# A change to a kernel

A Trainium2 kernel in Tile for eight cores. Each change is traced through the code before it is run; then its result is given, and at the end why.

## The kernel

This version passes the check below. Lines that stand in the diff are not repeated here, as marked.

~~~python
import concourse.bass as bass
from concourse import mybir
from concourse.libnrt import PhysicalAddress
from concourse.replica_groups import (
    get_dma_mask_from_physical,
    logical_to_physical_core_id,
)
BF = mybir.dt.bfloat16
F32 = mybir.dt.float32
AF = mybir.ActivationFunctionType
OP = mybir.AluOpType
AX = mybir.AxisListType
POOL = mybir.EngineType.Pool
SP = mybir.EngineType.SP
def input_shard_spec():
    eight = ("core_a", "core_b", "hbm")
    return {"x": (eight, None, None), "cond_128": (eight, None)}
def kernel(tc, ins, outs):
    nc = tc.nc
    out = outs[0]
    out_rows = out[:, :, :].flatten_outer_dims()
    with (
        tc.sbuf_pool(name="const", bufs=1) as cp,
        tc.sbuf_pool(name="work", bufs=2) as wp,
        tc.psum_pool(name="psum", bufs=6) as pp,
        tc.psum_pool(name="pacc", bufs=1) as pa,
    ):
        def bank(name="ps"):
            return pp.tile([128, 512], F32, tag="ps", name=name)
        def bank16(name="ps16"):
            return pp.tile([128, 1024], BF, tag="ps", name=name)
        def sb(shape, dt, name):
            return cp.tile(shape, dt, name=name, tag=name)
        eT = sb([128, 4], BF, "eT")
        W0 = sb([128, 128], BF, "W0")
        W1 = sb([128, 128], BF, "W1")
        W2 = sb([128, 8], BF, "W2")
        b0 = sb([128, 1], BF, "b0")
# ... lines 39 to 90 stand in the diff
        nc.vector.memset(ones[:], 1.0)
# ... lines 92 to 124 stand in the diff
        ls = sb([128, 2, 8], F32, "ls")
        nc.vector.tensor_tensor(out=ls[:], in0=lgv, in1=mx[:].unsqueeze(2).to_broadcast([128, 2, 8]), op=OP.subtract)
        le = sb([128, 2, 8], F32, "le")
        nc.scalar.activation(le[:], ls[:], AF.Exp)
        lsum = sb([128, 2], F32, "lsum")
# ... lines 130 to 144 stand in the diff
        nc.vector.tensor_scalar(out=bvs[:], in0=bv[:], scalar1=0.0, scalar2=2.0, op0=OP.is_ge, op1=OP.mult)
        nc.vector.tensor_scalar(out=bvs[:], in0=bvs[:], scalar1=-1.0, scalar2=None, op0=OP.add)
        bva = sb([24, 1], F32, "bva")
        nc.vector.tensor_reduce(out=bva[:], in_=bv[:], axis=AX.X, op=OP.add, apply_absolute_value=True)
        bvab = sb([24, 128], F32, "bvab")
        nc.vector.tensor_copy(out=bvab[:], in_=bva[:].to_broadcast([24, 128]))
        al_ps = bank("al_ps")
        nc.tensor.matmul(al_ps[:, 0:12], lhsT=bvab[:], rhs=selh[:], start=True, stop=True)
        al = sb([128, 12], F32, "al")
        nc.vector.tensor_copy(out=al[:], in_=al_ps[:, 0:12])
        sg_ps = bank16("sg_ps")
        nc.tensor.transpose(sg_ps[:, 0:24], bvs[:], ident[0:24, 0:24])
        sgT = sb([128, 24], F32, "sgT")
        nc.vector.tensor_copy(out=sgT[:], in_=sg_ps[:, 0:24])
        alqk = sb([128, 4], F32, "alqk")
        nc.vector.scalar_tensor_tensor(out=alqk[:], in0=al[:, 0:4], scalar=0.125, in1=al[:, 4:8], op0=OP.mult, op1=OP.mult)
        sc = sb([128, 8], F32, "sc")
        nc.vector.tensor_tensor(out=sc[:], in0=sgT[:, 0:8], in1=sgT[:, 8:16], op=OP.mult)
        nc.vector.tensor_tensor(
            out=sc[:].rearrange("p (h c) -> p h c", c=2),
            in0=sc[:].rearrange("p (h c) -> p h c", c=2),
            in1=alqk[:].unsqueeze(2).to_broadcast([128, 4, 2]),
            op=OP.mult,
        )
        av = sb([128, 4], F32, "av")
        nc.vector.tensor_scalar(out=av[:], in0=al[:, 8:12], scalar1=0.5, scalar2=None, op0=OP.mult)
        cmh = sb([128, 4, 128], F32, "cmh")
        nc.gpsimd.tensor_tensor(
            out=cmh[:],
            in0=cm[:].unsqueeze(1).to_broadcast([128, 4, 128]),
            in1=av[:].unsqueeze(2).to_broadcast([128, 4, 128]),
            op=OP.mult,
        )
# ... lines 178 to 183 stand in the diff
            for c in range(8):
                nc.tensor.transpose(t_ps[:, 128 * c : 128 * c + 128], xs[p][:, 128 * c : 128 * c + 128], ident)
            nc.scalar.copy(out=xT[p][:].rearrange("p c t -> p (c t)"), in_=t_ps[:])
        wq_ps = bank16("wq_ps")
        for c in range(8):
            nc.tensor.transpose(wq_ps[:, 16 * c : 16 * c + 16], Wq[:, 128 * c : 128 * c + 128], ident[0:16, 0:16])
        WqT = sb([128, 128], BF, "WqT")
        nc.vector.tensor_copy(out=WqT[:], in_=wq_ps[:, 0:128])
        WqS = sb([128, 8, 9, 16], BF, "WqS")
        for g in range(3):
            s_ps = bank("s_ps")
            for kk in range(3):
                k = 3 * g + kk
                o = s_ps[:, 128 * kk : 128 * kk + 128]
                nc.tensor.matmul(o, lhsT=D[:, 132 - k : 260 - k], rhs=WqT[:], start=True, stop=(k == 4))
                if k < 4:
                    nc.tensor.matmul(o[:, 0:112], lhsT=D[:, 4 - k : 132 - k], rhs=WqT[:, 16:128], start=False, stop=True)
                elif k > 4:
                    nc.tensor.matmul(o[:, 16:128], lhsT=D[:, 260 - k : 388 - k], rhs=WqT[:, 0:112], start=False, stop=True)
            nc.scalar.copy(
                out=WqS[:, :, 3 * g : 3 * g + 3, :].rearrange("p c k r -> p k c r"),
                in_=s_ps[:, 0:384].rearrange("p (k c r) -> p k c r", k=3, c=8),
            )
        sq_ps = bank("sq_ps")
        for c in range(8):
            nc.tensor.matmul(sq_ps[0:1, 0:16], lhsT=onesc[:], rhs=WqT[:, 16 * c : 16 * c + 16], start=(c == 0), stop=(c == 7))
        sq = sb([1, 32], F32, "sq")
        nc.vector.memset(sq[:], 0.0)
        nc.vector.tensor_copy(out=sq[:, 0:16], in_=sq_ps[0:1, 0:16])
        P_ps = [pa.tile([128, 9, 16], F32, name=f"P_ps{p}", tag=f"P_ps{p}") for p in range(2)]
# ... lines 214 to 228 stand in the diff
        WE = sb([128, 9, 8, 16], BF, "WE")
        cwv = cw[:].rearrange("p (i k) -> p k i", k=9)
        for k in range(9):
            nc.gpsimd.tensor_tensor(
                out=WE[:, k, :, :],
                in0=cwv[:, k, :].unsqueeze(1).to_broadcast([128, 8, 16]),
                in1=gmask[:].unsqueeze(2).to_broadcast([128, 8, 16]),
                op=OP.mult,
            )
        Wb = sb([128, 9, 128], BF, "Wb")
        for g, ks in enumerate((range(0, 8), range(8, 9))):
            w_ps = bank16("w_ps")
            for j, k in enumerate(ks):
                nc.tensor.transpose(w_ps[:, 128 * j : 128 * j + 128], WE[:, k, :, :].rearrange("p j i -> p (j i)"), ident)
# ... lines 243 to 251 stand in the diff
            for cc in range(2):
# ... lines 253 to 412 stand in the diff
~~~

## The check

Each version is built for the chip and then run in the instruction-level simulator with its race detector on. The run must end, and the outputs must be finite and agree with the reference within bounds. A version can fail by a data race, a semaphore race, a deadlock, NaN or inf, wrong values, a read of memory that it has not written, or a refusal by the build. The simulator fills memory that was never written with NaN and refuses most reads of bytes that still belong to an earlier tile. Tile gives a tile its slot at its first write; tiles of one tag take their slots in the order in which the code first writes them, while other ready work may be reordered; a deadlock over slots is found when the kernel is built.

## Change 1, to the kernel above

~~~diff
--- before.py
+++ after.py
@@ -39,52 +39,55 @@
         b1 = sb([128, 1], BF, "b1")
         b2 = sb([1, 8], BF, "b2")
         xs = [sb([128, 1024], BF, f"xs{p}") for p in range(2)]
-        wk = sb([128, 4, 2, 64], BF, "wk")
-        bk = sb([8, 2, 64], BF, "bk")
+        wk = sb([128, 4, 64], BF, "wk")
+        bk = sb([8, 64], BF, "bk")
         bv = sb([24, 128], BF, "bv")
         sgv = sb([128, 1024], BF, "sgv")
         cw = sb([128, 144], BF, "cw")
         ccw = sb([64, 128], BF, "ccw")
         fs = sb([1, 64], BF, "fs")
         Wq = sb([16, 1024], BF, "Wq")
-        keys = sb([64, 2, 16], BF, "keys")
+        keys = sb([64, 16], BF, "keys")
         A = sb([128, 4, 1024], BF, "A")
         Bw = sb([128, 8, 512], BF, "Bw")
         x_rows = ins["x"][:, :, :].flatten_outer_dims()
+        warm = sb([128, 512], BF, "warm")
+        nc.vector.memset(warm[:], 0.0)
+        pre = sb([1, 1], F32, "pre")
+        nc.scalar.activation(pre[:], warm[0:1, 0:1], AF.Gelu)
+        w_ps = bank("warm_ps")
+        for _ in range(9):
+            nc.tensor.matmul(w_ps[:], lhsT=warm[:, 0:128], rhs=warm[:], start=True, stop=True)
         nc.sync.dma_start(out=eT[:], in_=ins["cond_128"][:, :].rearrange("b d -> d b"), allow_slow_non_contiguous=True)
-        nc.scalar.dma_start(out=W0[:], in_=ins["L0_cond_W0"][:, :])
+        nc.sync.dma_start(out=W0[:], in_=ins["L0_cond_W0"][:, :])
         nc.gpsimd.dma_start(out=b0[:], in_=ins["L0_cond_b0"][:].unsqueeze(1))
+        nc.gpsimd.dma_start(out=b1[:], in_=ins["L0_cond_b1"][:].unsqueeze(1))
         nc.sync.dma_start(out=W1[:], in_=ins["L0_cond_W1"][:, :])
-        nc.gpsimd.dma_start(out=b1[:], in_=ins["L0_cond_b1"][:].unsqueeze(1))
-        nc.scalar.dma_start(out=W2[:], in_=ins["L0_cond_W2"][:, :])
+        nc.sync.dma_start(out=wk[:], in_=ins["L0_cond_weight"][:, :, :, 0].rearrange("k o i -> (k o) i").rearrange("(c p) i -> p c i", p=128))
+        nc.sync.dma_start(out=W2[:], in_=ins["L0_cond_W2"][:, :])
+        nc.sync.dma_start(out=xs[0][:], in_=x_rows[0:128, :])
         nc.sync.dma_start(out=b2[:], in_=ins["L0_cond_b2"][:].unsqueeze(0))
-        for p in range(2):
-            nc.sync.dma_start(out=xs[p][:], in_=x_rows[128 * p : 128 * p + 128, :])
-        wkr = ins["L0_cond_weight"][:, :, :, 0].rearrange("k o i -> (k o) i").rearrange("(c p) i -> p c i", p=128)
-        for d in range(2):
-            nc.sync.dma_start(out=wk[:, :, d, :], in_=wkr)
-            nc.gpsimd.dma_start(out=bk[:, d, :], in_=ins["L0_cond_bias_k"][:, :])
         for j, n in enumerate("qkv"):
             nc.sync.dma_start(
                 out=bv[8 * j : 8 * j + 8, :],
                 in_=ins[f"L0_attn_bv_{n}"][:, :].rearrange("h (c f) -> (h c) f", f=128),
             )
+        nc.sync.dma_start(out=bk[:], in_=ins["L0_cond_bias_k"][:, :])
+        nc.sync.dma_start(out=sgv[:], in_=ins["L0_attn_bv_v"][:, :].flatten().unsqueeze(0).to_broadcast([128, 1024]))
+        nc.sync.dma_start(out=xs[1][:], in_=x_rows[128:256, :])
         nc.sync.dma_start(out=Wq[:], in_=ins["L0_ffn_Wq_w"][:, :])
         for d in range(2):
             nc.sync.dma_start(
                 out=cw[64 * d : 64 * d + 64, :],
                 in_=ins["L0_cond2_weight"][:, :, :].rearrange("o i k -> o (i k)"),
             )
-        vflat = ins["L0_attn_bv_v"][:, :].flatten().unsqueeze(0)
-        nc.gpsimd.dma_start(out=sgv[:], in_=vflat.to_broadcast([128, 1024]))
-        nc.gpsimd.dma_start(out=ccw[:], in_=ins["L0_cond2_c_weight"][:, :])
-        nc.gpsimd.dma_start(out=fs[:], in_=ins["fside_S_0"][:].unsqueeze(0))
-        for d in range(2):
-            nc.gpsimd.dma_start(out=keys[:, d, :], in_=ins["L0_ffn_keys"][:, :])
+        nc.sync.dma_start(out=ccw[:], in_=ins["L0_cond2_c_weight"][:, :])
         nc.sync.dma_start(out=A[:], in_=ins["L0_ffn_A_w"][:, :].rearrange("(c p) l -> p c l", p=128))
+        nc.sync.dma_start(out=fs[:], in_=ins["fside_S_0"][:].unsqueeze(0))
+        nc.sync.dma_start(out=keys[:], in_=ins["L0_ffn_keys"][:, :])
         nc.sync.dma_start(out=Bw[:], in_=ins["L0_ffn_B_w"][:, :].rearrange("(c p) n -> p c n", p=128))
         D = sb([128, 388], BF, "D")
-        nc.gpsimd.memset(D[:], 0.0)
+        nc.vector.memset(D[:], 0.0)
         nc.gpsimd.affine_select(out=D[:], in_=D[:], pattern=[[-1, 388]], compare_op=OP.not_equal, fill=1.0, base=128, channel_multiplier=1)
         ident = D[:, 128:256]
         ones = sb([1, 128], BF, "ones")
@@ -92,33 +95,33 @@
         onesc = sb([128, 1], BF, "onesc")
         nc.vector.memset(onesc[:], 1.0)
         blk = sb([128, 2], F32, "blk")
-        nc.gpsimd.memset(blk[:], 0.0)
-        nc.gpsimd.memset(blk[0:64, 0:1], 1.0)
-        nc.gpsimd.memset(blk[64:128, 1:2], 1.0)
+        nc.vector.memset(blk[:], 0.0)
+        nc.vector.memset(blk[0:64, 0:1], 1.0)
+        nc.vector.memset(blk[64:128, 1:2], 1.0)
+        selh = sb([24, 12], F32, "selh")
+        nc.vector.memset(selh[:], 1.0 / 256.0)
+        nc.gpsimd.affine_select(out=selh[:], in_=selh[:], pattern=[[-2, 12]], compare_op=OP.is_ge, fill=0.0, base=0, channel_multiplier=1)
+        nc.gpsimd.affine_select(out=selh[:], in_=selh[:], pattern=[[2, 12]], compare_op=OP.is_ge, fill=0.0, base=1, channel_multiplier=-1)
+        cm = sb([128, 128], F32, "cm")
+        nc.vector.memset(cm[:], 1.0)
+        nc.gpsimd.affine_select(out=cm[:], in_=cm[:], pattern=[[1, 128]], compare_op=OP.is_ge, fill=0.0, base=0, channel_multiplier=-1)
+        nc.vector.memset(cm[0:64, 64:128], 0.0)
         gmask = sb([128, 8], BF, "gmask")
-        nc.gpsimd.memset(gmask[:], 1.0)
+        nc.vector.memset(gmask[:], 1.0)
         nc.gpsimd.affine_select(out=gmask[:], in_=gmask[:], pattern=[[-16, 8]], compare_op=OP.is_ge, fill=0.0, base=0, channel_multiplier=1)
         nc.gpsimd.affine_select(out=gmask[:], in_=gmask[:], pattern=[[16, 8]], compare_op=OP.is_ge, fill=0.0, base=15, channel_multiplier=-1)
-        cm = sb([128, 128], F32, "cm")
-        nc.gpsimd.memset(cm[:], 1.0)
-        nc.gpsimd.affine_select(out=cm[:], in_=cm[:], pattern=[[1, 128]], compare_op=OP.is_ge, fill=0.0, base=0, channel_multiplier=-1)
-        nc.gpsimd.memset(cm[0:64, 64:128], 0.0)
-        selh = sb([24, 12], F32, "selh")
-        nc.gpsimd.memset(selh[:], 1.0 / 256.0)
-        nc.gpsimd.affine_select(out=selh[:], in_=selh[:], pattern=[[-2, 12]], compare_op=OP.is_ge, fill=0.0, base=0, channel_multiplier=1)
-        nc.gpsimd.affine_select(out=selh[:], in_=selh[:], pattern=[[2, 12]], compare_op=OP.is_ge, fill=0.0, base=1, channel_multiplier=-1)
         h1 = bank("h1")
         nc.tensor.matmul(h1[:, 0:4], lhsT=W0[:], rhs=eT[:], start=True, stop=True)
         h1T = sb([128, 4], BF, "h1T")
         nc.scalar.activation(h1T[:], h1[:, 0:4], AF.Gelu, bias=b0[:])
         h2 = bank("h2")
         nc.tensor.matmul(h2[:, 0:4], lhsT=W1[:], rhs=h1T[:], start=True, stop=True)
-        h2T = sb([128, 4, 64], BF, "h2T")
-        nc.scalar.activation(h2T[:], h2[:, 0:4].unsqueeze(2).to_broadcast([128, 4, 64]), AF.Gelu, bias=b1[:])
+        h2T = sb([128, 4], BF, "h2T")
+        nc.scalar.activation(h2T[:], h2[:, 0:4], AF.Gelu, bias=b1[:])
         lg = bank("lg")
         for p in range(2):
-            nc.tensor.matmul(lg[:, 8 * p : 8 * p + 8], lhsT=h2T[:, 2 * p : 2 * p + 2, :], rhs=W2[:], start=True, stop=False)
-            nc.tensor.matmul(lg[:, 8 * p : 8 * p + 8], lhsT=ones[:], rhs=b2[:], start=False, stop=True)
+            nc.tensor.matmul(lg[:, 8 * p : 8 * p + 8], lhsT=ones[:], rhs=b2[:], start=True, stop=False)
+            nc.tensor.matmul(lg[:, 8 * p : 8 * p + 8], lhsT=h2T[:, 2 * p : 2 * p + 2].unsqueeze(2).to_broadcast([128, 2, 64]), rhs=W2[:], start=False, stop=True)
         lgv = lg[:, 0:16].rearrange("q (p k) -> q p k", p=2)
         mx = sb([128, 2], F32, "mx")
         nc.vector.tensor_reduce(out=mx[:], in_=lgv, axis=AX.X, op=OP.max)
@@ -130,15 +133,15 @@
         nc.vector.tensor_reduce(out=lsum[:], in_=le[:], axis=AX.X, op=OP.add)
         lr = sb([128, 2], F32, "lr")
         nc.vector.reciprocal(lr[:], lsum[:])
-        att = sb([128, 2, 8], F32, "att")
-        nc.vector.tensor_tensor(out=att[:], in0=le[:], in1=lr[:].unsqueeze(2).to_broadcast([128, 2, 8]), op=OP.mult)
+        blr = sb([128, 2, 2], F32, "blr")
+        nc.vector.tensor_tensor(out=blr[:], in0=blk[:].unsqueeze(1).to_broadcast([128, 2, 2]), in1=lr[:].unsqueeze(2).to_broadcast([128, 2, 2]), op=OP.mult)
         wt_ps = bank16("wt_ps")
         for c in range(4):
-            nc.tensor.transpose(wt_ps[:, 128 * c : 128 * c + 128], wk[:, c, :, :].rearrange("p d i -> p (d i)"), ident)
+            nc.tensor.matmul(wt_ps[:, 128 * c : 128 * c + 128], lhsT=wk[:, c, :].unsqueeze(1).to_broadcast([128, 2, 64]), rhs=ident, is_transpose=True)
         WT = sb([128, 8, 64], BF, "WT")
         nc.vector.tensor_copy(out=WT[:].rearrange("p k o -> p (k o)"), in_=wt_ps[:, 0:512])
         bk_ps = bank16("bk_ps")
-        nc.tensor.transpose(bk_ps[:, 0:8], bk[:].rearrange("k d o -> k (d o)"), ident[0:8, 0:8])
+        nc.tensor.matmul(bk_ps[:, 0:8], lhsT=bk[:].unsqueeze(1).to_broadcast([8, 2, 64]), rhs=ident[0:8, 0:8], is_transpose=True)
         bkT = sb([128, 8], F32, "bkT")
         nc.vector.tensor_copy(out=bkT[:], in_=bk_ps[:, 0:8])
         bvs = sb([24, 128], BF, "bvs")
@@ -178,6 +181,139 @@
         sv = sb([128, 1024], BF, "sv")
         nc.vector.tensor_scalar(out=sv[:], in0=sgv[:], scalar1=0.0, scalar2=2.0, op0=OP.is_ge, op1=OP.mult)
         nc.vector.tensor_scalar(out=sv[:], in0=sv[:], scalar1=-1.0, scalar2=None, op0=OP.add)
+        def attention(p):
+            prod = wp.tile([128, 8, 64], F32, name="prod")
+            nc.vector.tensor_tensor(out=prod[:], in0=WT[:], in1=le[:, p, :].unsqueeze(2).to_broadcast([128, 8, 64]), op=OP.mult)
+            agg = wp.tile([128, 64], F32, name="agg")
+            nc.vector.tensor_reduce(out=agg[:], in_=prod[:].rearrange("p k o -> p o k"), axis=AX.X, op=OP.add)
+            ag = wp.tile([128, 2, 64], BF, name="ag")
+            nc.vector.tensor_tensor(out=ag[:], in0=agg[:].unsqueeze(1).to_broadcast([128, 2, 64]), in1=blr[:, p, :].unsqueeze(2).to_broadcast([128, 2, 64]), op=OP.mult)
+            abp = wp.tile([128, 8], F32, name="abp")
+            nc.vector.tensor_tensor(out=abp[:], in0=le[:, p, :], in1=bkT[:], op=OP.mult)
+            ab = wp.tile([128, 1], F32, name="ab")
+            nc.vector.tensor_reduce(out=ab[:], in_=abp[:], axis=AX.X, op=OP.add)
+            nc.vector.tensor_scalar(out=ab[:], in0=ab[:], scalar1=lr[:, p : p + 1], scalar2=None, op0=OP.mult)
+            abb = wp.tile([128, 128], BF, name="abb")
+            nc.vector.tensor_copy(out=abb[:], in_=ab[:].to_broadcast([128, 128]))
+            agf = ag[:].rearrange("p b o -> p (b o)")
+            cT = wp.tile([128, 8, 128], BF, name="cT")
+            cTw = wp.tile([128, 8, 128], BF, name="cTw")
+            for g in range(2):
+                c_ps = bank("c_ps")
+                nc.tensor.matmul(c_ps[:], lhsT=abb[:], rhs=ident.unsqueeze(1).to_broadcast([128, 4, 128]), start=True, stop=False)
+                for j in range(4):
+                    c = 4 * g + j
+                    nc.tensor.matmul(c_ps[:, 128 * j : 128 * j + 128], lhsT=xs[p][:, 128 * c : 128 * c + 128], rhs=agf, start=False, stop=(j == 3))
+                nc.scalar.copy(out=cT[:, 4 * g : 4 * g + 4, :].rearrange("p c t -> p (c t)"), in_=c_ps[:])
+                nc.vector.tensor_tensor(
+                    out=cTw[:, 4 * g : 4 * g + 4, :],
+                    in0=c_ps[:].rearrange("p (c t) -> p c t", c=4),
+                    in1=sc[:, 4 * g : 4 * g + 4].unsqueeze(2).to_broadcast([128, 4, 128]),
+                    op=OP.mult,
+                )
+            cv = wp.tile([128, 1024], BF, name="cv")
+            for g in range(2):
+                v_ps = bank("v_ps")
+                nc.tensor.matmul(v_ps[:], lhsT=agf, rhs=xs[p][:, 512 * g : 512 * g + 512], start=True, stop=True)
+                nc.vector.scalar_tensor_tensor(out=cv[:, 512 * g : 512 * g + 512], in0=v_ps[:], scalar=ab[:], in1=sv[:, 512 * g : 512 * g + 512], op0=OP.add, op1=OP.mult)
+            s_ps = bank("s_ps")
+            for h in range(4):
+                for j in range(2):
+                    nc.tensor.matmul(s_ps[:, 128 * h : 128 * h + 128], lhsT=cT[:, 2 * h + j, :], rhs=cTw[:, 2 * h + j, :], start=(j == 0), stop=(j == 1))
+            th = wp.tile([128, 512], F32, name="th")
+            nc.scalar.activation(th[:], s_ps[:], AF.Tanh)
+            at = wp.tile([128, 4, 128], BF, name="at")
+            nc.vector.scalar_tensor_tensor(out=at[:].rearrange("p h t -> p (h t)"), in0=th[:], scalar=1.0, in1=cmh[:].rearrange("p h t -> p (h t)"), op0=OP.add, op1=OP.mult)
+            x1 = wp.tile([128, 1032], BF, name="x1")
+            nc.gpsimd.memset(x1[:, 0:4], 0.0)
+            nc.gpsimd.memset(x1[:, 1028:1032], 0.0)
+            for g in range(2):
+                o_ps = bank("o_ps")
+                for hh in range(2):
+                    h = 2 * g + hh
+                    nc.tensor.matmul(o_ps[:, 256 * hh : 256 * hh + 256], lhsT=at[:, h, :], rhs=cv[:, 256 * h : 256 * h + 256], start=True, stop=True)
+                nc.vector.tensor_tensor(out=x1[:, 4 + 512 * g : 516 + 512 * g], in0=o_ps[:], in1=xs[p][:, 512 * g : 512 * g + 512], op=OP.add)
+            oT = wp.tile([128, 8, 128], BF, name="oT")
+            for g in range(2):
+                t_ps = bank("ot_ps")
+                for j in range(4):
+                    c = 4 * g + j
+                    nc.tensor.matmul(t_ps[:, 128 * j : 128 * j + 128], lhsT=cv[:, 128 * c : 128 * c + 128], rhs=at[:, c // 2, :], start=True, stop=True)
+                nc.scalar.copy(out=oT[:, 4 * g : 4 * g + 4, :].rearrange("p c t -> p (c t)"), in_=t_ps[:])
+            return x1, oT
+        def router(p, oT):
+            for c in range(8):
+                nc.tensor.matmul(P_ps[p][:].rearrange("p k r -> p (k r)"), lhsT=oT[:, c, :], rhs=WqS[:, c, :, :].rearrange("p k r -> p (k r)"), start=False, stop=(c == 7))
+            P2 = wp.tile([128, 9, 32], BF, name="P2")
+            nc.vector.tensor_copy(out=P2[:, :, 0:16], in_=P_ps[p][:])
+            nc.vector.tensor_tensor(out=P2[:, :, 16:32], in0=P_ps[p][:], in1=P2[:, :, 0:16], op=OP.subtract)
+            q_ps = bank("q_ps")
+            for k in range(9):
+                nc.tensor.matmul(q_ps[0:32, 0:128], lhsT=P2[:, k, :], rhs=Wb[:, k, :], start=(k == 0), stop=False)
+            nc.tensor.matmul(q_ps[0:32, 0:128], lhsT=sq[:], rhs=cb[0:1, 128 * p : 128 * p + 128], start=False, stop=True)
+            qT = wp.tile([32, 128], F32, name="qT")
+            nc.vector.tensor_copy(out=qT[:], in_=q_ps[0:32, 0:128])
+            r_ps = bank("r_ps")
+            nc.tensor.matmul(r_ps[:, 0:64], lhsT=qT[:], rhs=kT[:], start=True, stop=True)
+            rs = wp.tile([128, 64], F32, name="rs")
+            nc.vector.tensor_copy(out=rs[:], in_=r_ps[:, 0:64])
+            m1 = wp.tile([128, 8], F32, name="m1")
+            nc.vector.max(out=m1[:], in_=rs[:])
+            nm = wp.tile([128, 1], F32, name="nm")
+            nc.vector.tensor_scalar(out=nm[:], in0=m1[:, 0:1], scalar1=-1.0, scalar2=None, op0=OP.mult)
+            ex = wp.tile([128, 64], F32, name="ex")
+            nc.scalar.activation(ex[:], rs[:], AF.Exp, bias=nm[:])
+            rs2 = wp.tile([128, 64], F32, name="rs2")
+            nc.vector.match_replace(out=rs2[:], in_to_replace=m1[:], in_values=rs[:], imm_value=-3.0e38)
+            m2 = wp.tile([128, 8], F32, name="m2")
+            nc.vector.max(out=m2[:], in_=rs2[:])
+            rs3 = wp.tile([128, 64], F32, name="rs3")
+            nc.vector.match_replace(out=rs3[:], in_to_replace=m2[:], in_values=rs2[:], imm_value=-3.0e38)
+            gu = wp.tile([128, 64], F32, name="gu")
+            den = wp.tile([128, 1], F32, name="den")
+            nc.vector.scalar_tensor_tensor(out=gu[:], in0=rs3[:], scalar=-2.9e38, in1=ex[:], op0=OP.is_le, op1=OP.mult, accum_out=den[:])
+            rd = wp.tile([128, 1], F32, name="rd")
+            nc.vector.reciprocal(rd[:], den[:])
+            gt = wp.tile([128, 64], BF, name="gt")
+            nc.vector.tensor_scalar(out=gt[:], in0=gu[:], scalar1=rd[:], scalar2=2.0, op0=OP.mult, op1=OP.mult)
+            g_ps = bank("g_ps")
+            for n in range(4):
+                nc.tensor.matmul(g_ps[:, 128 * n : 128 * n + 128], lhsT=gt[:, 16 * n : 16 * n + 16].unsqueeze(2).to_broadcast([128, 16, 8]), rhs=ident, start=True, stop=True)
+            gT = wp.tile([128, 512], BF, name="gT")
+            nc.scalar.copy(out=gT[:], in_=g_ps[:])
+            return gT
+        def conv(p, x1):
+            yT = wp.tile([128, 8, 128], BF, name="yT")
+            for g in range(2):
+                y_ps = bank("y_ps")
+                for j in range(4):
+                    c = 4 * g + j
+                    for k in range(9):
+                        nc.tensor.matmul(y_ps[:, 128 * j : 128 * j + 128], lhsT=x1[:, 128 * c + k : 128 * c + k + 128], rhs=Wb[:, k, :], start=(k == 0), stop=(k == 8))
+                nc.vector.tensor_tensor(
+                    out=yT[:, 4 * g : 4 * g + 4, :],
+                    in0=y_ps[:].rearrange("p (c t) -> p c t", c=4),
+                    in1=cb[:, 128 * p : 128 * p + 128].unsqueeze(1).to_broadcast([128, 4, 128]),
+                    op=OP.add,
+                )
+            return yT
+        def experts(p, x1, yT, gT):
+            z_ps = bank("z_ps")
+            for n in range(4):
+                for c in range(8):
+                    nc.tensor.matmul(z_ps[:, 128 * n : 128 * n + 128], lhsT=AT[:, c, 128 * n : 128 * n + 128], rhs=yT[:, c, :], start=(c == 0), stop=(c == 7))
+            zg = wp.tile([128, 512], BF, name="zg")
+            for n in range(0, 4, 2):
+                nc.vector.tensor_tensor(out=zg[:, 128 * n : 128 * n + 256], in0=z_ps[:, 128 * n : 128 * n + 256], in1=gT[:, 128 * n : 128 * n + 256], op=OP.mult)
+            o_sb = wp.tile([128, 1024], BF, name="o_sb")
+            for g in range(2):
+                f_ps = bank("f_ps")
+                for n in range(4):
+                    nc.tensor.matmul(f_ps[:], lhsT=zg[:, 128 * n : 128 * n + 128], rhs=BT[:, n, 512 * g : 512 * g + 512], start=(n == 0), stop=(n == 3))
+                nc.vector.tensor_tensor(out=o_sb[:, 512 * g : 512 * g + 512], in0=f_ps[:], in1=x1[:, 4 + 512 * g : 516 + 512 * g], op=OP.add)
+            return o_sb
+        x1s, oTs, gTs, yTs, o_sbs = {}, {}, {}, {}, {}
+        x1s[0], oTs[0] = attention(0)
         xT = [sb([128, 8, 128], BF, f"xT{p}") for p in range(2)]
         for p in range(2):
             t_ps = bank16("t_ps")
@@ -214,15 +350,14 @@
         for p in range(2):
             for c in range(8):
                 nc.tensor.matmul(P_ps[p][:].rearrange("p k r -> p (k r)"), lhsT=xT[p][:, c, :], rhs=WqS[:, c, :, :].rearrange("p k r -> p (k r)"), start=(c == 0), stop=False)
+        x1s[1], oTs[1] = attention(1)
         cc_ps = bank16("cc_ps")
         nc.tensor.transpose(cc_ps[:, 0:64], ccw[:], ident[0:64, 0:64])
         ccwT = sb([128, 64], BF, "ccwT")
         nc.vector.tensor_copy(out=ccwT[:], in_=cc_ps[:, 0:64])
-        eTb = sb([128, 4, 128], BF, "eTb")
-        nc.gpsimd.tensor_copy(out=eTb[:], in_=eT[:].unsqueeze(2).to_broadcast([128, 4, 128]))
         cb_ps = bank("cb_ps")
         for b in range(4):
-            nc.tensor.matmul(cb_ps[:, 64 * b : 64 * b + 64], lhsT=eTb[:, b, :], rhs=ccwT[:], start=True, stop=False)
+            nc.tensor.matmul(cb_ps[:, 64 * b : 64 * b + 64], lhsT=eT[:, b : b + 1].to_broadcast([128, 128]), rhs=ccwT[:], start=True, stop=False)
             nc.tensor.matmul(cb_ps[:, 64 * b : 64 * b + 64], lhsT=ones[:], rhs=fs[:], start=False, stop=True)
         cb = sb([128, 256], F32, "cb")
         nc.vector.tensor_copy(out=cb[:], in_=cb_ps[:, 0:256])
@@ -243,9 +378,12 @@
             n = len(ks)
             nc.vector.tensor_copy(out=Wb[:, ks[0] : ks[0] + n, :].rearrange("p k o -> p (k o)"), in_=w_ps[:, 0 : 128 * n])
         k_ps = bank16("k_ps")
-        nc.tensor.transpose(k_ps[0:32, 0:64], keys[:].rearrange("e d r -> e (d r)"), ident[0:64, 0:64])
+        nc.tensor.matmul(k_ps[0:32, 0:64], lhsT=keys[:].unsqueeze(1).to_broadcast([64, 2, 16]), rhs=ident[0:64, 0:64], is_transpose=True)
         kT = sb([32, 64], F32, "kT")
         nc.vector.tensor_copy(out=kT[:], in_=k_ps[0:32, 0:64])
+        gTs[0] = router(0, oTs[0])
+        yTs[0] = conv(0, x1s[0])
+        gTs[1] = router(1, oTs[1])
         AT = sb([128, 8, 512], BF, "AT")
         for c in range(0, 8, 2):
             a_ps = bank16("a_ps")
@@ -253,160 +391,39 @@
                 for n in range(4):
                     nc.tensor.transpose(a_ps[:, 512 * cc + 128 * n : 512 * cc + 128 * n + 128], A[:, n, 128 * (c + cc) : 128 * (c + cc) + 128], ident)
             (nc.vector.tensor_copy if c % 4 else nc.scalar.copy)(out=AT[:, c : c + 2, :].rearrange("p c n -> p (c n)"), in_=a_ps[:])
+        yTs[1] = conv(1, x1s[1])
         BT = sb([128, 4, 1024], BF, "BT")
         for n in range(4):
             b_ps = bank16("b_ps")
             for c in range(8):
                 nc.tensor.transpose(b_ps[:, 128 * c : 128 * c + 128], Bw[:, c, 128 * n : 128 * n + 128], ident)
             (nc.vector.tensor_copy if n % 2 else nc.scalar.copy)(out=BT[:, n, :], in_=b_ps[:])
-        recv = cp.tile([128, 8, 2, 1024], BF, name="recv", tag="recv")
-        with tc.collective(replica_groups=[list(range(8))], shared_outs=[recv[:]], sems=2) as cc:
-            o_sbs = []
+        for p in range(2):
+            o_sbs[p] = experts(p, x1s[p], yTs[p], gTs[p])
+        recv = cp.tile([128, 2, 8, 1024], BF, name="recv", tag="recv")
+        masks = {r: get_dma_mask_from_physical(logical_to_physical_core_id(r, 0), logical_to_physical_core_id(0, 0)) for r in range(8)}
+        total = sum(bin(masks[r]).count("1") for r in range(1, 8))
+        orows = out_rows.rearrange("(r q) c -> q r c", q=256)
+        with tc.collective(replica_groups=[list(range(8))], shared_outs=[recv[:]], sems=4) as cc:
             for p in range(2):
-                prod = wp.tile([128, 8, 64], F32, name="prod")
-                nc.vector.tensor_tensor(out=prod[:], in0=WT[:], in1=att[:, p, :].unsqueeze(2).to_broadcast([128, 8, 64]), op=OP.mult)
-                agg = wp.tile([128, 64], F32, name="agg")
-                nc.vector.tensor_reduce(out=agg[:], in_=prod[:].rearrange("p k o -> p o k"), axis=AX.X, op=OP.add)
-                ag = wp.tile([128, 2, 64], BF, name="ag")
-                nc.vector.tensor_tensor(out=ag[:], in0=agg[:].unsqueeze(1).to_broadcast([128, 2, 64]), in1=blk[:].unsqueeze(2).to_broadcast([128, 2, 64]), op=OP.mult)
-                abp = wp.tile([128, 8], F32, name="abp")
-                nc.vector.tensor_tensor(out=abp[:], in0=att[:, p, :], in1=bkT[:], op=OP.mult)
-                ab = wp.tile([128, 1], F32, name="ab")
-                nc.vector.tensor_reduce(out=ab[:], in_=abp[:], axis=AX.X, op=OP.add)
-                abb = wp.tile([128, 128], BF, name="abb")
-                nc.vector.tensor_copy(out=abb[:], in_=ab[:].to_broadcast([128, 128]))
-                agf = ag[:].rearrange("p b o -> p (b o)")
-                cT = wp.tile([128, 8, 128], BF, name="cT")
-                cTw = wp.tile([128, 8, 128], BF, name="cTw")
                 for g in range(2):
-                    c_ps = bank("c_ps")
-                    nc.tensor.matmul(c_ps[:], lhsT=abb[:], rhs=ident.unsqueeze(1).to_broadcast([128, 4, 128]), start=True, stop=False)
-                    for j in range(4):
-                        c = 4 * g + j
-                        nc.tensor.matmul(c_ps[:, 128 * j : 128 * j + 128], lhsT=xs[p][:, 128 * c : 128 * c + 128], rhs=agf, start=False, stop=(j == 3))
-                    nc.scalar.copy(out=cT[:, 4 * g : 4 * g + 4, :].rearrange("p c t -> p (c t)"), in_=c_ps[:])
-                    nc.vector.tensor_tensor(
-                        out=cTw[:, 4 * g : 4 * g + 4, :],
-                        in0=c_ps[:].rearrange("p (c t) -> p c t", c=4),
-                        in1=sc[:, 4 * g : 4 * g + 4].unsqueeze(2).to_broadcast([128, 4, 128]),
-                        op=OP.mult,
-                    )
-                cv = wp.tile([128, 1024], BF, name="cv")
-                for g in range(2):
-                    v_ps = bank("v_ps")
-                    nc.tensor.matmul(v_ps[:], lhsT=agf, rhs=xs[p][:, 512 * g : 512 * g + 512], start=True, stop=True)
-                    nc.vector.scalar_tensor_tensor(out=cv[:, 512 * g : 512 * g + 512], in0=v_ps[:], scalar=ab[:], in1=sv[:, 512 * g : 512 * g + 512], op0=OP.add, op1=OP.mult)
-                s_ps = bank("s_ps")
-                for h in range(4):
-                    for j in range(2):
-                        nc.tensor.matmul(s_ps[:, 128 * h : 128 * h + 128], lhsT=cT[:, 2 * h + j, :], rhs=cTw[:, 2 * h + j, :], start=(j == 0), stop=(j == 1))
-                th = wp.tile([128, 512], F32, name="th")
-                nc.scalar.activation(th[:], s_ps[:], AF.Tanh)
-                at = wp.tile([128, 4, 128], BF, name="at")
-                nc.vector.scalar_tensor_tensor(out=at[:].rearrange("p h t -> p (h t)"), in0=th[:], scalar=1.0, in1=cmh[:].rearrange("p h t -> p (h t)"), op0=OP.add, op1=OP.mult)
-                x1 = wp.tile([128, 1032], BF, name="x1")
-                nc.gpsimd.memset(x1[:, 0:4], 0.0)
-                nc.gpsimd.memset(x1[:, 1028:1032], 0.0)
-                for g in range(2):
-                    o_ps = bank("o_ps")
-                    for hh in range(2):
-                        h = 2 * g + hh
-                        nc.tensor.matmul(o_ps[:, 256 * hh : 256 * hh + 256], lhsT=at[:, h, :], rhs=cv[:, 256 * h : 256 * h + 256], start=True, stop=True)
-                    nc.vector.tensor_tensor(out=x1[:, 4 + 512 * g : 516 + 512 * g], in0=o_ps[:], in1=xs[p][:, 512 * g : 512 * g + 512], op=OP.add)
-                oT = wp.tile([128, 8, 128], BF, name="oT")
-                for g in range(2):
-                    t_ps = bank("ot_ps")
-                    for j in range(4):
-                        c = 4 * g + j
-                        nc.tensor.matmul(t_ps[:, 128 * j : 128 * j + 128], lhsT=cv[:, 128 * c : 128 * c + 128], rhs=at[:, c // 2, :], start=True, stop=True)
-                    nc.scalar.copy(out=oT[:, 4 * g : 4 * g + 4, :].rearrange("p c t -> p (c t)"), in_=t_ps[:])
-                for c in range(8):
-                    nc.tensor.matmul(P_ps[p][:].rearrange("p k r -> p (k r)"), lhsT=oT[:, c, :], rhs=WqS[:, c, :, :].rearrange("p k r -> p (k r)"), start=False, stop=(c == 7))
-                P2 = wp.tile([128, 9, 32], BF, name="P2")
-                nc.vector.tensor_copy(out=P2[:, :, 0:16], in_=P_ps[p][:])
-                nc.vector.tensor_tensor(out=P2[:, :, 16:32], in0=P_ps[p][:], in1=P2[:, :, 0:16], op=OP.subtract)
-                q_ps = bank("q_ps")
-                for k in range(9):
-                    nc.tensor.matmul(q_ps[0:32, 0:128], lhsT=P2[:, k, :], rhs=Wb[:, k, :], start=(k == 0), stop=False)
-                nc.tensor.matmul(q_ps[0:32, 0:128], lhsT=sq[:], rhs=cb[0:1, 128 * p : 128 * p + 128], start=False, stop=True)
-                qT = wp.tile([32, 128], F32, name="qT")
-                nc.vector.tensor_copy(out=qT[:], in_=q_ps[0:32, 0:128])
-                r_ps = bank("r_ps")
-                nc.tensor.matmul(r_ps[:, 0:64], lhsT=qT[:], rhs=kT[:], start=True, stop=True)
-                rs = wp.tile([128, 64], F32, name="rs")
-                nc.vector.tensor_copy(out=rs[:], in_=r_ps[:, 0:64])
-                m1 = wp.tile([128, 8], F32, name="m1")
-                nc.vector.max(out=m1[:], in_=rs[:])
-                nm = wp.tile([128, 1], F32, name="nm")
-                nc.vector.tensor_scalar(out=nm[:], in0=m1[:, 0:1], scalar1=-1.0, scalar2=None, op0=OP.mult)
-                ex = wp.tile([128, 64], F32, name="ex")
-                nc.scalar.activation(ex[:], rs[:], AF.Exp, bias=nm[:])
-                rs2 = wp.tile([128, 64], F32, name="rs2")
-                nc.vector.match_replace(out=rs2[:], in_to_replace=m1[:], in_values=rs[:], imm_value=-3.0e38)
-                m2 = wp.tile([128, 8], F32, name="m2")
-                nc.vector.max(out=m2[:], in_=rs2[:])
-                rs3 = wp.tile([128, 64], F32, name="rs3")
-                nc.vector.match_replace(out=rs3[:], in_to_replace=m2[:], in_values=rs2[:], imm_value=-3.0e38)
-                gu = wp.tile([128, 64], F32, name="gu")
-                den = wp.tile([128, 1], F32, name="den")
-                nc.vector.scalar_tensor_tensor(out=gu[:], in0=rs3[:], scalar=-2.9e38, in1=ex[:], op0=OP.is_le, op1=OP.mult, accum_out=den[:])
-                rd = wp.tile([128, 1], F32, name="rd")
-                nc.vector.reciprocal(rd[:], den[:])
-                gt = wp.tile([128, 64], BF, name="gt")
-                nc.vector.tensor_scalar(out=gt[:], in0=gu[:], scalar1=rd[:], scalar2=2.0, op0=OP.mult, op1=OP.mult)
-                gb = wp.tile([128, 64, 8], BF, name="gb")
-                nc.gpsimd.tensor_copy(out=gb[:], in_=gt[:].unsqueeze(2).to_broadcast([128, 64, 8]))
-                yT = wp.tile([128, 8, 128], BF, name="yT")
-                for g in range(2):
-                    y_ps = bank("y_ps")
-                    for j in range(4):
-                        c = 4 * g + j
-                        for k in range(9):
-                            nc.tensor.matmul(y_ps[:, 128 * j : 128 * j + 128], lhsT=x1[:, 128 * c + k : 128 * c + k + 128], rhs=Wb[:, k, :], start=(k == 0), stop=(k == 8))
-                    nc.vector.tensor_tensor(
-                        out=yT[:, 4 * g : 4 * g + 4, :],
-                        in0=y_ps[:].rearrange("p (c t) -> p c t", c=4),
-                        in1=cb[:, 128 * p : 128 * p + 128].unsqueeze(1).to_broadcast([128, 4, 128]),
-                        op=OP.add,
-                    )
-                z_ps = bank("z_ps")
-                for n in range(4):
-                    for c in range(8):
-                        nc.tensor.matmul(z_ps[:, 128 * n : 128 * n + 128], lhsT=AT[:, c, 128 * n : 128 * n + 128], rhs=yT[:, c, :], start=(c == 0), stop=(c == 7))
-                z = wp.tile([128, 512], BF, name="z")
-                nc.scalar.copy(out=z[:], in_=z_ps[:])
-                g_ps = bank("g_ps")
-                for n in range(4):
-                    nc.tensor.matmul(g_ps[:, 128 * n : 128 * n + 128], lhsT=gb[:, 16 * n : 16 * n + 16, :].rearrange("p e r -> p (e r)"), rhs=ident, start=True, stop=True)
-                zg = wp.tile([128, 512], BF, name="zg")
-                nc.vector.tensor_tensor(out=zg[:], in0=g_ps[:], in1=z[:], op=OP.mult)
-                o_sb = wp.tile([128, 1024], BF, name="o_sb")
-                o_sbs.append(o_sb)
-                for g in range(2):
-                    f_ps = bank("f_ps")
-                    for n in range(4):
-                        nc.tensor.matmul(f_ps[:], lhsT=zg[:, 128 * n : 128 * n + 128], rhs=BT[:, n, 512 * g : 512 * g + 512], start=(n == 0), stop=(n == 3))
-                    nc.vector.tensor_tensor(out=o_sb[:, 512 * g : 512 * g + 512], in0=f_ps[:], in1=x1[:, 4 + 512 * g : 516 + 512 * g], op=OP.add)
-                node = 128
-                masks = {r: get_dma_mask_from_physical(logical_to_physical_core_id(r, 0), logical_to_physical_core_id(0, 0)) for r in range(8)}
-                total = sum(bin(masks[r]).count("1") for r in range(1, 8))
-                for arm in tc.SwitchCoreId([POOL, SP], n=2 * node):
-                    rank = arm.logical % 8
-                    root = logical_to_physical_core_id(arm.logical - rank, arm.node_id_4)
-                    if rank == 0:
-                        if p == 0:
-                            cc.wait_entry_barrier(synchronizes=[recv[:]])
-                        cc.wait_inc(cc.sems[p], total, acquire=[recv[:, :, p, :]])
-                        nc.sync.dma_start(out=out_rows[128 * p : 128 * p + 128, :], in_=o_sb[:])
-                        for r in range(1, 8):
-                            nc.sync.dma_start(out=out_rows[256 * r + 128 * p : 256 * r + 128 * p + 128, :], in_=recv[:, r, p, :])
-                    else:
-                        dst = PhysicalAddress.from_phys(root)
-                        cc.remote_dma(
-                            recv[:, rank, p, :],
-                            o_sb[:],
-                            remote_sem=cc.sems[p],
-                            pid=dst.pnc,
-                            routing_id=dst.rid,
-                            dma_engine_mask=get_dma_mask_from_physical(arm.pa.phys, root),
-                        )
+                    cols = slice(512 * g, 512 * g + 512)
+                    for arm in tc.SwitchCoreId([POOL, SP], n=256):
+                        rank = arm.logical % 8
+                        root = logical_to_physical_core_id(arm.logical - rank, arm.node_id_4)
+                        if rank == 0:
+                            if p == 0 and g == 0:
+                                cc.wait_entry_barrier(synchronizes=[recv[:]])
+                            nc.sync.dma_start(out=orows[128 * p : 128 * p + 128, 0, cols], in_=o_sbs[p][:, cols])
+                            cc.wait_inc(cc.sems[2 * p + g], total, acquire=[recv[:, p, :, cols]])
+                            nc.sync.dma_start(out=orows[128 * p : 128 * p + 128, 1:8, cols], in_=recv[:, p, 1:8, cols])
+                        else:
+                            dst = PhysicalAddress.from_phys(root)
+                            cc.remote_dma(
+                                recv[:, p, rank, cols],
+                                o_sbs[p][:, cols],
+                                remote_sem=cc.sems[2 * p + g],
+                                pid=dst.pnc,
+                                routing_id=dst.rid,
+                                dma_engine_mask=get_dma_mask_from_physical(arm.pa.phys, root),
+                            )
~~~

### Trace

1. The diff, hunk by hunk.
 - Loads: `wk`, `bk`, `keys` lose their duplicate axis; the scalar loads and most of the gpsimd loads move to `nc.sync`; `warm` and `pre` are new, with nine matmuls into a "ps" tile `warm_ps`.
 - Masks: memsets move from gpsimd to vector, and `selh`, `cm`, `gmask` are reordered.
 - Conditioning: `h2T` shrinks to [128, 4]; the `lg` pair swaps order; `att` gives way to `blr`; three transposes become `matmul(..., is_transpose=True)` with broadcast `lhsT`.
 - The loop body becomes `attention`, `router`, `conv`, `experts`, called at new places; `gb` and `z` go, `gT` comes.
 - `cb_ps` takes a broadcast of `eT`; `eTb` goes.
 - Collective: `recv` is [128, 2, 8, 1024], `sems=4`, four switches, each over a 512-column half.

2. Warm-up. `nc.vector.memset(warm[:], 0.0)` writes all 512 columns before the matmuls and `pre` read them. The output, 512 fp32, is exactly one 2 KiB bank. Each matmul has `start=True`, and nothing reads the result. PSUM is 6 "ps" banks plus `P_ps0` and `P_ps1`, 8 in all, unchanged. The Python name `w_ps` is rebound later, before its transposes use it. Closed.

3. Loads. Could a queue change need a cast, which the Trainium skill's DMA page allows only on the GpSimd path? `sgv` reads `L0_attn_bv_v`, which the old code already loaded by `nc.sync` into the BF tile `bv`. The DRAM dtypes of `ccw`, `fs`, `keys` and `bk` are not printed; the other plain loads into BF tiles from sync and scalar give no sign of a mixed set. Nothing printed shows a cast. Shapes agree: `wk` [128, 4, 64] against `p c i`, `bk` [8, 64], `keys` [64, 16]. Every load still precedes its reads.

4. Masks. `D`, `selh`, `cm` and `gmask` each get a vector memset, then gpsimd selects on the same tile, which Tile orders. `cm[0:64, 64:128]` is still cleared after its select. `blk` is fully zeroed before its two blocks are set. Values are unchanged.

5. `lg`. For p=0: `ones`×`b2` into columns 0:8 with `start=True`, then `h2T`×`W2` with `start=False`. For p=1 the same at 8:16. In printed order, p=0 has finished before p=1's start clears the bank's bits; data stays, so both sums are right. Question: as `ones` and `b2` may be ready before `h2T`, can p=1's start be scheduled between p=0's two matmuls? If so, p=0's second matmul would overwrite and lose the bias. Both groups are in one tile and one bank. Tile tracks dependencies by bank within a tensor, and two TensorE instructions on one bank get queue order. Read as program order on that queue, that closes it, and matmuls complete in program order. This rests on that reading of the tracker and stays the weakest closure. `cb_ps` has the same form: its `fs` load now follows `A`, and each b has a start before a `start=False` matmul on `fs`; the same edge covers it.

6. Broadcast stationaries. `h2T[:, 2*p:2*p+2].unsqueeze(2)` to [128, 2, 64] gives 128 columns, column t from batch 2p + t//64, as the old materialised tile did. `eT[:, b:b+1]` to [128, 128] repeats one column. Steps of 0 and 1 lie inside the fast-weight-load range. Dim 0 still steps partitions.

7. Transposes. `wk[:, c, :]` broadcast to [128, 2, 64] is M=128, rhs `ident` N=128, output bf16 columns 128c:128c+128; at c=3 they end at 512 of 1024. `bk` is K=8, M=128, N=8. `keys` is K=64, M=32, N=64 into `k_ps[0:32, 0:64]`. The data sit as `lhsT` with identity moving, the skill's `in.T @ identity`. Output dtype equals input dtype, and counts are even from even starts, so the paired 2-byte writes land properly. Absent start flags do no harm, as such transposes never accumulate.

8. Algebra. `blr[q,p,d] = blk[q,d]*lr[q,p]`. `agg` is now the sum of `WT*le`, and `ag = agg*blr` restores the factor `lr` with the same block mask. `ab` sums `le*bkT` and is multiplied by `lr[:, p:p+1]` before `abb` and the `cv` op read it. Since `le` is exp of a value at most 0, scaling is safe. Reductions still write F32.

9. Names at each call. `attention(0)` reads `WT`, `le`, `blr`, `bkT`, `lr`, `ident`, `sc`, `sv`, `cmh`, `xs`: all written above it. `router(0)` reads `P_ps`, `WqS`, `Wb`, `sq`, `cb`, `kT`; `kT` is written just before the call. `conv` needs `Wb` and `cb`; `experts` follows `AT` and `BT`. No late name is read early.

10. `P_ps`. For each p, c=0 of the `xT` loop starts the group, 7 more follow, then `router(p)` adds 8 with `start=False`, the last stopping. Each p has its own bank, so no other start clears its bits. `oT` for p=1 is complete before `router(1)`.

11. Slots. Every "work" name is created once per p: two tiles over two slots, so no slot is reused; `x1s[0]` may live to the end. For "ps", each tile's readers follow its writes closely and depend only on tiles written earlier, except `warm_ps`, which has no reader. With 6 slots taken in code order, a waiting tile always waits on work that can finish. No cycle. SBUF shrinks: `gT` replaces `z` at equal size, `gb` goes, and `warm` equals `eTb` in bytes.

12. `router` and `experts`. `gt[:, 16n:16n+16]` to [128, 16, 8] gives 128 columns in (e r) order, as `gb` did. `gT` is SBUF BF. The product takes `z_ps` as its only PSUM input, columns 0:256 then 256:512, all 512 written. The vector engine reads after PE's same-bank writes in program order, serialised by Tile.

13. Collective, sends. p=0,g=0 uses semaphore 0; p=0,g=1 uses 1; p=1,g=0 uses 2; p=1,g=1 uses 3. Each rank 1 to 7 sends one DMA per semaphore, and the root waits for `total`, the mask bits of seven senders. No semaphore serves two waits. Destinations `recv[:, p, rank, cols]` are disjoint. Both halves of `o_sbs[p]` are written earlier.

14. Collective, reads. The root's local store is put before the wait but reads only `o_sbs`. The acquire covers `recv[:, p, :, cols]`, and the store reads ranks 1:8 of it, all delivered. The root waits for the entry barrier once, in the first switch. `orows` is [256, 8, 1024]; the slice is [128, 7, 512] on both sides. Row 256r+128p+q gets rank r: correct, and slot 0 of `recv` is never read.

15. Weighing. The riskiest point is the swapped `lg` pair, closed by same-bank queue order. The new remote reads are closed by `cc.wait_inc(cc.sems[2 * p + g], total, ...)`. No certain fault was found, so the forecast is a pass.

Verdict before the run: it passes the check (chance of passing: 77 in 100).

### Result

The version was refused by the build.

~~~text
AssertionError: matmul: the stationary operand (lhsT) lowers to [[4, 128], [1, 2], [0, 64]], which must be a [K, M] pattern with exactly one free dimension (got 3 dims including the partition dim); slice or rearrange lhsT so its free dims merge (the compiler back end: "RHS AP can only have one free dimension")
~~~

## Trying a fix

The message prints the stationary operand as `[[4, 128], [1, 2], [0, 64]]`. A row of 4 is `h2T`, now [128, 4]; `h2T[:, 2 * p : 2 * p + 2].unsqueeze(2).to_broadcast([128, 2, 64])` adds column step 1, count 2, and a repeat of step 0, count 64. One free dimension would need the outer step to equal 64*0 = 0, so 1 and 0 cannot merge. Step 6 checked values and step range, not dimension count. The same slip stands in `wk`, `bk` and `keys` (step 0 outside step 1) and in `gt` (step 1 outside step 0). The broadcast of `eT` has only `[0, 128]` and stays. The repair here supplies these five operands dense. `h2T` can be widened by its activation; the others take one on-chip copy each, which keeps the single loads the change wanted.

~~~diff
--- before.py
+++ after.py
@@ -117,10 +117,10 @@
         h2 = bank("h2")
         nc.tensor.matmul(h2[:, 0:4], lhsT=W1[:], rhs=h1T[:], start=True, stop=True)
-        h2T = sb([128, 4], BF, "h2T")
-        nc.scalar.activation(h2T[:], h2[:, 0:4], AF.Gelu, bias=b1[:])
+        h2T = sb([128, 4, 64], BF, "h2T")
+        nc.scalar.activation(h2T[:], h2[:, 0:4].unsqueeze(2).to_broadcast([128, 4, 64]), AF.Gelu, bias=b1[:])
         lg = bank("lg")
         for p in range(2):
             nc.tensor.matmul(lg[:, 8 * p : 8 * p + 8], lhsT=ones[:], rhs=b2[:], start=True, stop=False)
-            nc.tensor.matmul(lg[:, 8 * p : 8 * p + 8], lhsT=h2T[:, 2 * p : 2 * p + 2].unsqueeze(2).to_broadcast([128, 2, 64]), rhs=W2[:], start=False, stop=True)
+            nc.tensor.matmul(lg[:, 8 * p : 8 * p + 8], lhsT=h2T[:, 2 * p : 2 * p + 2, :], rhs=W2[:], start=False, stop=True)
         lgv = lg[:, 0:16].rearrange("q (p k) -> q p k", p=2)
         mx = sb([128, 2], F32, "mx")
@@ -136,11 +136,15 @@
         blr = sb([128, 2, 2], F32, "blr")
         nc.vector.tensor_tensor(out=blr[:], in0=blk[:].unsqueeze(1).to_broadcast([128, 2, 2]), in1=lr[:].unsqueeze(2).to_broadcast([128, 2, 2]), op=OP.mult)
+        wk2 = sb([128, 4, 2, 64], BF, "wk2")
+        nc.vector.tensor_copy(out=wk2[:], in_=wk[:].unsqueeze(2).to_broadcast([128, 4, 2, 64]))
         wt_ps = bank16("wt_ps")
         for c in range(4):
-            nc.tensor.matmul(wt_ps[:, 128 * c : 128 * c + 128], lhsT=wk[:, c, :].unsqueeze(1).to_broadcast([128, 2, 64]), rhs=ident, is_transpose=True)
+            nc.tensor.transpose(wt_ps[:, 128 * c : 128 * c + 128], wk2[:, c, :, :].rearrange("p d i -> p (d i)"), ident)
         WT = sb([128, 8, 64], BF, "WT")
         nc.vector.tensor_copy(out=WT[:].rearrange("p k o -> p (k o)"), in_=wt_ps[:, 0:512])
         bk_ps = bank16("bk_ps")
-        nc.tensor.matmul(bk_ps[:, 0:8], lhsT=bk[:].unsqueeze(1).to_broadcast([8, 2, 64]), rhs=ident[0:8, 0:8], is_transpose=True)
+        bk2 = sb([8, 2, 64], BF, "bk2")
+        nc.vector.tensor_copy(out=bk2[:], in_=bk[:].unsqueeze(1).to_broadcast([8, 2, 64]))
+        nc.tensor.transpose(bk_ps[:, 0:8], bk2[:].rearrange("k d o -> k (d o)"), ident[0:8, 0:8])
         bkT = sb([128, 8], F32, "bkT")
         nc.vector.tensor_copy(out=bkT[:], in_=bk_ps[:, 0:8])
@@ -277,7 +281,9 @@
             gt = wp.tile([128, 64], BF, name="gt")
             nc.vector.tensor_scalar(out=gt[:], in0=gu[:], scalar1=rd[:], scalar2=2.0, op0=OP.mult, op1=OP.mult)
+            gb = wp.tile([128, 64, 8], BF, name="gb")
+            nc.gpsimd.tensor_copy(out=gb[:], in_=gt[:].unsqueeze(2).to_broadcast([128, 64, 8]))
             g_ps = bank("g_ps")
             for n in range(4):
-                nc.tensor.matmul(g_ps[:, 128 * n : 128 * n + 128], lhsT=gt[:, 16 * n : 16 * n + 16].unsqueeze(2).to_broadcast([128, 16, 8]), rhs=ident, start=True, stop=True)
+                nc.tensor.matmul(g_ps[:, 128 * n : 128 * n + 128], lhsT=gb[:, 16 * n : 16 * n + 16, :].rearrange("p e r -> p (e r)"), rhs=ident, start=True, stop=True)
             gT = wp.tile([128, 512], BF, name="gT")
             nc.scalar.copy(out=gT[:], in_=g_ps[:])
@@ -379,5 +385,7 @@
             nc.vector.tensor_copy(out=Wb[:, ks[0] : ks[0] + n, :].rearrange("p k o -> p (k o)"), in_=w_ps[:, 0 : 128 * n])
         k_ps = bank16("k_ps")
-        nc.tensor.matmul(k_ps[0:32, 0:64], lhsT=keys[:].unsqueeze(1).to_broadcast([64, 2, 16]), rhs=ident[0:64, 0:64], is_transpose=True)
+        keys2 = sb([64, 2, 16], BF, "keys2")
+        nc.vector.tensor_copy(out=keys2[:], in_=keys[:].unsqueeze(1).to_broadcast([64, 2, 16]))
+        nc.tensor.transpose(k_ps[0:32, 0:64], keys2[:].rearrange("e d r -> e (d r)"), ident[0:64, 0:64])
         kT = sb([32, 64], F32, "kT")
         nc.vector.tensor_copy(out=kT[:], in_=k_ps[0:32, 0:64])
~~~

Each patched stationary is dense, so its free dimensions merge into one, as they did in the passing version, and column order is unchanged. The copies add under 4 KiB per partition of SBUF, two slots of `gb` included, and no PSUM tile. What remains is what the refusal hid: the step-0 `eT` stationary, the swapped `lg` pair, whose two groups share a bank, the longer lives of the "work" tiles, and the four-way collective. A pass is more likely than not. Chance of passing: 74 in 100.

The patched version passed the check.

The run confirms that dense stationaries clear the refusal, and that the step-0 `eT` operand, the swapped `lg` pair and the four-way collective pass as they stand; the patched version was not run on a chip. The patch cures the fault. It gives up the narrow `h2T`, the direct broadcasts of the five operands and the removal of `gb` with its gpsimd copy. The message prints the pattern of `h2T` alone; that the other four would be refused follows from its rule. The five operands were mended together, so the run does not test each hunk alone. No further place needs mending.

## Why change 1 failed

The rule that decides the case comes from the message: `lhsT` must be a [K, M] pattern with exactly one free dimension. In these operands two free dimensions merge into one only where the outer step equals the inner step times the inner count. Before the change these stationaries were written out at full width, by an activation, by duplicate loads or by the `gb` copy, so their dimensions merged.

On a chip. The build refuses this version, so no program exists and nothing reaches a chip.

The trace in hindsight. Step 6 went wrong. It took `.to_broadcast([128, 2, 64])` as "128 columns" and closed on "Steps of 0 and 1 lie inside the fast-weight-load range", a range for one column step, without asking whether two steps can be one pattern. Step 7 did the same for `wk`, `bk` and `keys`, and step 12 for `gt`, whose column order it did check.

The removed lines showed the contrast: `h2T`, `wk`, `bk`, `keys` and `gb` were all materialised at full width, and all but `h2T` were passed through a merging rearrange, as in `.rearrange("p e r -> p (e r)")` for `gb`. The moving operand `ident.unsqueeze(1).to_broadcast([128, 4, 128])` in the passing code is `rhs`, so it gave no licence for `lhsT`. The old `h2T[:, 2 * p : 2 * p + 2, :]` needed no rearrange, because its dims merge; the patched version uses it again.

Step 15 named the `lg` pair as the riskiest point and forecast a pass, though the build refuses the operands of steps 6, 7 and 12. The patched version keeps that pair's new order and passes.

To carry over. When a change feeds a matmul's `lhsT` from a broadcast view in place of a materialised tile, write out its [step, count] pairs and check that the free dims merge into one (outer step = inner step × inner count, for steps other than 0). A broadcast accepted as `rhs` says nothing about `lhsT`.
